# Dummy matmuls that keep the tensor engine busy, and early activation-table loads, around the expert phase of the fp32 adaLN block

A Trainium2 kernel in raw Bass, reviewed for correctness before it was run.

## The reference

~~~python
import numpy as np
import jax
import jax.numpy as jnp
def _softmax(x, axis=-1):
    return jax.nn.softmax(x, axis=axis)
def _gelu(x):
    return jax.nn.gelu(x, approximate=True)
def _silu(x):
    return jax.nn.silu(x)
def _sigmoid(x):
    return jax.nn.sigmoid(x)
def _layernorm(x, axis=-1, eps=1e-05):
    m = jnp.mean(x, axis=axis, keepdims=True)
    v = jnp.var(x, axis=axis, keepdims=True)
    return (x - m) / jnp.sqrt(v + eps)
def _scatter_add(tgt, idx, src, axis=0):
    return tgt.at[idx].add(src)
def _segment_sum(src, seg, n):
    return jax.ops.segment_sum(src, seg, n)
kernel_name = 'mk_adaln_d1_jaxref_r8_2e1930'
def setup_inputs(seed: int=0):
    np.random.seed(seed)
    _w = jnp.asarray
    def _L0_attn_setup():
        import jax, jax.numpy as jnp
        import numpy as np
        B, L, H, I, K, G = (2, 512, 128, 256, 4, 8)
        EPS = 1e-05
        def _layernorm(x, g, b):
            m = x.mean(-1, keepdims=True)
            v = jnp.var(x, axis=-1, keepdims=True)
            return (x - m) * jax.lax.rsqrt(v + EPS) * g + b
        key = jax.random.key(seed)
        ks = jax.random.split(key, 8)
        s = 0.02
        return {'hidden_states': jax.random.normal(ks[0], (B, L, H), jnp.float32), 'in_proj_w': jax.random.normal(ks[1], (2 * I, H), jnp.float32) * s, 'conv_w': jax.random.normal(ks[2], (I, I // G, K), jnp.float32) * s, 'conv_b': jax.random.normal(ks[3], (I,), jnp.float32) * s, 'ln_g': jnp.ones((I,), jnp.float32), 'ln_b': jnp.zeros((I,), jnp.float32), 'fc_w': jax.random.normal(ks[4], (H, I), jnp.float32) * s, 'fc_b': jnp.zeros((H,), jnp.float32), 'cproj_w': jax.random.normal(ks[5], (I, H), jnp.float32) * s, 'cproj_b': jnp.zeros((I,), jnp.float32), 'out_w': jax.random.normal(ks[6], (H, I), jnp.float32) * s}
    _L0_attn_in = _L0_attn_setup()
    def _L0_ffn_setup():
        import jax, jax.numpy as jnp
        import numpy as np
        B, L, D = (4, 256, 128)
        H = 16
        E = 16
        NS = 16
        S = NS // E
        F = 512
        EPS = 1e-05
        def _layernorm(x, g, b):
            mu = jnp.mean(x, axis=-1, keepdims=True)
            var = jnp.mean(jnp.square(x - mu), axis=-1, keepdims=True)
            return (x - mu) * jax.lax.rsqrt(var + EPS) * g + b
        def _mha(q, k, v, Wq, bq, Wk, bk, Wv, bv, Wo, bo):
            Bq, Lq, Dm = q.shape
            dh = Dm // H
            qh = (q @ Wq + bq).reshape(Bq, Lq, H, dh)
            kh = (k @ Wk + bk).reshape(Bq, -1, H, dh)
            vh = (v @ Wv + bv).reshape(Bq, -1, H, dh)
            scores = jnp.einsum('bqhd,bkhd->bhqk', qh, kh) / jnp.asarray(np.sqrt(dh), q.dtype)
            attn = jax.nn.softmax(scores, axis=-1)
            out = jnp.einsum('bhqk,bkhd->bqhd', attn, vh).reshape(Bq, Lq, Dm)
            return out @ Wo + bo
        key = jax.random.key(seed)
        ks = jax.random.split(key, 32)
        s = 0.02
        d = {}
        d['x'] = jax.random.normal(ks[0], (B, L, D), jnp.float32)
        d['slot_query'] = jax.random.normal(ks[1], (1, NS, D), jnp.float32) * 0.01
        for i, nm in enumerate(['d_Wq', 'd_Wk', 'd_Wv', 'd_Wo']):
            d[nm] = jax.random.normal(ks[2 + i], (D, D), jnp.float32) * s
        for nm in ['d_bq', 'd_bk', 'd_bv', 'd_bo']:
            d[nm] = jnp.zeros((D,), jnp.float32)
        for i, nm in enumerate(['c_Wq', 'c_Wk', 'c_Wv', 'c_Wo']):
            d[nm] = jax.random.normal(ks[6 + i], (D, D), jnp.float32) * s
        for nm in ['c_bq', 'c_bk', 'c_bv', 'c_bo']:
            d[nm] = jnp.zeros((D,), jnp.float32)
        d['e_ln_g'] = jnp.ones((E, D), jnp.float32)
        d['e_ln_b'] = jnp.zeros((E, D), jnp.float32)
        d['e_W1'] = jax.random.normal(ks[10], (E, D, F), jnp.float32) * s
        d['e_b1'] = jnp.zeros((E, F), jnp.float32)
        d['e_Wg'] = jax.random.normal(ks[11], (E, D, F), jnp.float32) * s
        d['e_bg'] = jnp.zeros((E, F), jnp.float32)
        d['e_W2'] = jax.random.normal(ks[12], (E, F, D), jnp.float32) * s
        d['e_b2'] = jnp.zeros((E, D), jnp.float32)
        return d
    _L0_ffn_in = _L0_ffn_setup()
    _L0_c = _w((lambda *s: np.random.randn(*s).astype(np.float32) * 0.05)(16, 128))
    _L0_wmod = _w((lambda *s: np.random.randn(*s).astype(np.float32) * 0.05)(128, 6 * 128) * 128 ** (-0.5))
    _d = {'L0_attn_hidden_states': _L0_attn_in['hidden_states'], 'L0_attn_in_proj_w': _L0_attn_in['in_proj_w'], 'L0_attn_conv_w': _L0_attn_in['conv_w'], 'L0_attn_conv_b': _L0_attn_in['conv_b'], 'L0_attn_ln_g': _L0_attn_in['ln_g'], 'L0_attn_ln_b': _L0_attn_in['ln_b'], 'L0_attn_fc_w': _L0_attn_in['fc_w'], 'L0_attn_fc_b': _L0_attn_in['fc_b'], 'L0_attn_cproj_w': _L0_attn_in['cproj_w'], 'L0_attn_cproj_b': _L0_attn_in['cproj_b'], 'L0_attn_out_w': _L0_attn_in['out_w'], 'L0_ffn_slot_query': _L0_ffn_in['slot_query'], 'L0_ffn_d_Wq': _L0_ffn_in['d_Wq'], 'L0_ffn_d_Wk': _L0_ffn_in['d_Wk'], 'L0_ffn_d_Wv': _L0_ffn_in['d_Wv'], 'L0_ffn_d_Wo': _L0_ffn_in['d_Wo'], 'L0_ffn_d_bq': _L0_ffn_in['d_bq'], 'L0_ffn_d_bk': _L0_ffn_in['d_bk'], 'L0_ffn_d_bv': _L0_ffn_in['d_bv'], 'L0_ffn_d_bo': _L0_ffn_in['d_bo'], 'L0_ffn_c_Wq': _L0_ffn_in['c_Wq'], 'L0_ffn_c_Wk': _L0_ffn_in['c_Wk'], 'L0_ffn_c_Wv': _L0_ffn_in['c_Wv'], 'L0_ffn_c_Wo': _L0_ffn_in['c_Wo'], 'L0_ffn_c_bq': _L0_ffn_in['c_bq'], 'L0_ffn_c_bk': _L0_ffn_in['c_bk'], 'L0_ffn_c_bv': _L0_ffn_in['c_bv'], 'L0_ffn_c_bo': _L0_ffn_in['c_bo'], 'L0_ffn_e_ln_g': _L0_ffn_in['e_ln_g'], 'L0_ffn_e_ln_b': _L0_ffn_in['e_ln_b'], 'L0_ffn_e_W1': _L0_ffn_in['e_W1'], 'L0_ffn_e_b1': _L0_ffn_in['e_b1'], 'L0_ffn_e_Wg': _L0_ffn_in['e_Wg'], 'L0_ffn_e_bg': _L0_ffn_in['e_bg'], 'L0_ffn_e_W2': _L0_ffn_in['e_W2'], 'L0_ffn_e_b2': _L0_ffn_in['e_b2'], 'L0_c': _L0_c, 'L0_wmod': _L0_wmod}
    _x0 = _d['L0_attn_hidden_states']
    _d['L0_attn_hidden_states'] = jax.random.normal(jax.random.fold_in(jax.random.key(seed), 1), (16, 256, 128), dtype=_x0.dtype)
    del _x0
    return _d
def reference(L0_attn_hidden_states, L0_attn_in_proj_w, L0_attn_conv_w, L0_attn_conv_b, L0_attn_ln_g, L0_attn_ln_b, L0_attn_fc_w, L0_attn_fc_b, L0_attn_cproj_w, L0_attn_cproj_b, L0_attn_out_w, L0_ffn_slot_query, L0_ffn_d_Wq, L0_ffn_d_Wk, L0_ffn_d_Wv, L0_ffn_d_Wo, L0_ffn_d_bq, L0_ffn_d_bk, L0_ffn_d_bv, L0_ffn_d_bo, L0_ffn_c_Wq, L0_ffn_c_Wk, L0_ffn_c_Wv, L0_ffn_c_Wo, L0_ffn_c_bq, L0_ffn_c_bk, L0_ffn_c_bv, L0_ffn_c_bo, L0_ffn_e_ln_g, L0_ffn_e_ln_b, L0_ffn_e_W1, L0_ffn_e_b1, L0_ffn_e_Wg, L0_ffn_e_bg, L0_ffn_e_W2, L0_ffn_e_b2, L0_c, L0_wmod):
    def _L0_attn_ref(hidden_states, in_proj_w, conv_w, conv_b, ln_g, ln_b, fc_w, fc_b, cproj_w, cproj_b, out_w):
        import jax, jax.numpy as jnp
        import numpy as np
        B, L, H, I, K, G = (2, 512, 128, 256, 4, 8)
        EPS = 1e-05
        def _layernorm(x, g, b):
            m = x.mean(-1, keepdims=True)
            v = jnp.var(x, axis=-1, keepdims=True)
            return (x - m) * jax.lax.rsqrt(v + EPS) * g + b
        p = hidden_states @ in_proj_w.T
        h, gate = (p[..., :I], p[..., I:])
        gate = jax.nn.silu(gate)
        hc = jnp.transpose(h, (0, 2, 1))
        conv = jax.lax.conv_general_dilated(hc, conv_w, window_strides=(1,), padding=[(K - 1, 0)], feature_group_count=G, dimension_numbers=('NCH', 'OIH', 'NCH'))
        conv = conv + conv_b[None, :, None]
        h = jnp.transpose(conv, (0, 2, 1)) * gate
        residual = h
        hn = _layernorm(h, ln_g, ln_b)
        m = jax.nn.silu(hn @ fc_w.T + fc_b) @ cproj_w.T + cproj_b
        h = m + residual
        return h @ out_w.T
    def _L0_ffn_ref(x, slot_query, d_Wq, d_Wk, d_Wv, d_Wo, d_bq, d_bk, d_bv, d_bo, c_Wq, c_Wk, c_Wv, c_Wo, c_bq, c_bk, c_bv, c_bo, e_ln_g, e_ln_b, e_W1, e_b1, e_Wg, e_bg, e_W2, e_b2):
        import jax, jax.numpy as jnp
        import numpy as np
        B, L, D = (4, 256, 128)
        H = 16
        E = 16
        NS = 16
        S = NS // E
        F = 512
        EPS = 1e-05
        def _layernorm(x, g, b):
            mu = jnp.mean(x, axis=-1, keepdims=True)
            var = jnp.mean(jnp.square(x - mu), axis=-1, keepdims=True)
            return (x - mu) * jax.lax.rsqrt(var + EPS) * g + b
        def _mha(q, k, v, Wq, bq, Wk, bk, Wv, bv, Wo, bo):
            Bq, Lq, Dm = q.shape
            dh = Dm // H
            qh = (q @ Wq + bq).reshape(Bq, Lq, H, dh)
            kh = (k @ Wk + bk).reshape(Bq, -1, H, dh)
            vh = (v @ Wv + bv).reshape(Bq, -1, H, dh)
            scores = jnp.einsum('bqhd,bkhd->bhqk', qh, kh) / jnp.asarray(np.sqrt(dh), q.dtype)
            attn = jax.nn.softmax(scores, axis=-1)
            out = jnp.einsum('bhqk,bkhd->bqhd', attn, vh).reshape(Bq, Lq, Dm)
            return out @ Wo + bo
        Bx = x.shape[0]
        q = jnp.broadcast_to(slot_query, (Bx, NS, D))
        o = q + _mha(q, x, x, d_Wq, d_bq, d_Wk, d_bk, d_Wv, d_bv, d_Wo, d_bo)
        os = o.reshape(Bx, E, S, D)
        h = _layernorm(os, e_ln_g[None, :, None, :], e_ln_b[None, :, None, :])
        u = jax.nn.silu(jnp.einsum('besd,edf->besf', h, e_W1) + e_b1[None, :, None, :])
        g = jax.nn.silu(jnp.einsum('besd,edf->besf', h, e_Wg) + e_bg[None, :, None, :])
        y = jnp.einsum('besf,efd->besd', u * g, e_W2) + e_b2[None, :, None, :]
        o = o + y.reshape(Bx, NS, D)
        out = _mha(x, o, o, c_Wq, c_bq, c_Wk, c_bk, c_Wv, c_bv, c_Wo, c_bo)
        return out
    x = L0_attn_hidden_states
    mod = (_silu(L0_c) @ L0_wmod).reshape(L0_c.shape[0], 6, 1, -1)
    sa, ca, ga, sb, cb, gb = (mod[:, 0], mod[:, 1], mod[:, 2], mod[:, 3], mod[:, 4], mod[:, 5])
    ga = (2 * (ga >= 0) - 1) * jnp.maximum(jnp.abs(ga), 0.25)
    gb = (2 * (gb >= 0) - 1) * jnp.maximum(jnp.abs(gb), 0.25)
    h = _layernorm(x, axis=-1) * (1 + ca) + sa
    x = x + ga * _L0_attn_ref(h, L0_attn_in_proj_w, L0_attn_conv_w, L0_attn_conv_b, L0_attn_ln_g, L0_attn_ln_b, L0_attn_fc_w, L0_attn_fc_b, L0_attn_cproj_w, L0_attn_cproj_b, L0_attn_out_w)
    h = _layernorm(x, axis=-1) * (1 + cb) + sb
    x = x + gb * _L0_ffn_ref(h, L0_ffn_slot_query, L0_ffn_d_Wq, L0_ffn_d_Wk, L0_ffn_d_Wv, L0_ffn_d_Wo, L0_ffn_d_bq, L0_ffn_d_bk, L0_ffn_d_bv, L0_ffn_d_bo, L0_ffn_c_Wq, L0_ffn_c_Wk, L0_ffn_c_Wv, L0_ffn_c_Wo, L0_ffn_c_bq, L0_ffn_c_bk, L0_ffn_c_bv, L0_ffn_c_bo, L0_ffn_e_ln_g, L0_ffn_e_ln_b, L0_ffn_e_W1, L0_ffn_e_b1, L0_ffn_e_Wg, L0_ffn_e_bg, L0_ffn_e_W2, L0_ffn_e_b2)
    return x
_drawn_inputs = setup_inputs
def setup_inputs(seed=0):
    import zlib
    import numpy as np
    out = dict(_drawn_inputs(seed))
    spreads = {'L0_attn_ln_g': (1.0, 0.6),
     'L0_attn_ln_b': (0.0, 0.8),
     'L0_attn_fc_b': (0.0, 0.8),
     'L0_attn_cproj_b': (0.0, 0.8),
     'L0_ffn_d_bq': (0.0, 0.8),
     'L0_ffn_d_bk': (0.0, 2.0),
     'L0_ffn_d_bv': (0.0, 0.8),
     'L0_ffn_d_bo': (0.0, 0.8),
     'L0_ffn_c_bq': (0.0, 0.8),
     'L0_ffn_c_bk': (0.0, 2.0),
     'L0_ffn_c_bv': (0.0, 2.0),
     'L0_ffn_c_bo': (0.0, 2.0),
     'L0_ffn_e_ln_g': (1.0, 0.6),
     'L0_ffn_e_ln_b': (0.0, 0.8),
     'L0_ffn_e_b1': (0.0, 0.8),
     'L0_ffn_e_bg': (0.0, 0.8),
     'L0_ffn_e_b2': (0.0, 0.8)}
    factors = {'L0_attn_in_proj_w': 8.0,
     'L0_attn_conv_w': 8.0,
     'L0_attn_conv_b': 8.0,
     'L0_attn_fc_w': 8.0,
     'L0_attn_cproj_w': 8.0,
     'L0_attn_out_w': 6.52,
     'L0_ffn_slot_query': 8.0,
     'L0_ffn_d_Wq': 8.0,
     'L0_ffn_d_Wk': 8.0,
     'L0_ffn_d_Wv': 8.0,
     'L0_ffn_d_Wo': 8.0,
     'L0_ffn_c_Wq': 8.0,
     'L0_ffn_c_Wk': 8.0,
     'L0_ffn_c_Wv': 8.0,
     'L0_ffn_c_Wo': 8.0,
     'L0_ffn_e_W1': 8.0,
     'L0_ffn_e_Wg': 8.0,
     'L0_ffn_e_W2': 8.0}
    for name, (base, spread) in spreads.items():
        noise = np.random.default_rng([zlib.crc32(name.encode()), seed]).standard_normal(out[name].shape)
        drawn = base * np.exp(spread * noise) if base else spread * noise
        out[name] = jnp.asarray(drawn.astype(out[name].dtype))
    for name, factor in factors.items():
        out[name] = (out[name] * factor).astype(out[name].dtype)
    return out
~~~

## The kernel before

This version passed the check below.

Parts that the change does not touch are left out, as marked.

~~~python
from contextlib import ExitStack
import numpy as np
import concourse.bass as bass
from concourse import mybir
F32 = mybir.dt.float32
ALU = mybir.AluOpType
ACT = mybir.ActivationFunctionType
AX_X = mybir.AxisListType.X
P = 128
D = 128
NS = 16
T = 256
TT = T // P
I = 256
IC = I // P
K = 4
CG = 32
G = I // CG
H = 16
DH = D // H
S = 16
HS = H * S
HC = HS // P
HPC = H // HC
F = 512
FC = F // P
Q = 32
EG = P // Q
NG = S // EG
JC = D // HC
EPS = 1e-5
# ... lines 32 to 38 left out
SETUP_PARTS, SETUP_W = columns([
    ("ident", P), ("c_t", NS), ("slot_t", S), ("vec", 17), ("pad", 3), ("w_h", IC * D), ("conv_w", IC * K * CG),
    ("wmod", 6 * D), ("d_wq", D), ("w_gate_t", I), ("mask_j", H), ("mask_r", HPC),
    ("fc_t", IC * D), ("out_t", IC * D), ("cproj", IC * D), ("d_wk_t", D), ("d_wv", D), ("d_wo", D), ("c_wq", D),
    ("c_wo", D)])
SETUP_LOADS = (0, SETUP_PARTS["wmod"][0], SETUP_PARTS["fc_t"][0], SETUP_W)
X_LOADS = (0, 2, 4, 10, NS)
LATE_PARTS, LATE_W = columns([
    ("c_wk", D), ("c_wv", D), ("e_g_t", S), ("e_b_t", S), ("e_b2_t", S)])
VEC = {n: i for i, n in enumerate([
# ... lines 49 to 64 left out
def adaln_block_kernel(nc, x_tok, x_feat, setup_w, late_w, e_w1, e_wg, e_w2, e_b1, e_bg, out):
    ctx = ExitStack()
    with ctx:
        def sb(name, *shape):
            return ctx.enter_context(nc.sbuf_tensor(name, [P, *shape], F32))
        def sem(name):
            return ctx.enter_context(nc.semaphore(name))
# ... lines 72 to 84 left out
                a, b = at[0], at[0] + int(np.prod(shape))
                at[0] = b
                names = " ".join("abc"[:len(shape)])
                return base[:, a:b].rearrange(f"p ({names}) -> p {names}", **dict(zip("abc", shape)))
            return carve
        def part(name):
            a, b = SETUP_PARTS[name]
            return sw[:, a:b]
        def late(name):
            a, b = LATE_PARTS[name]
            return lw[:, a:b]
        def vec(name):
            a = SETUP_PARTS["vec"][0] + VEC[name]
            return sw[:, a:a + 1]
        ident = part("ident")
        conv_w = part("conv_w").rearrange("p (c k o) -> p c k o", c=IC, k=K)
        w_h = part("w_h").rearrange("p (c d) -> p c d", c=IC)
        w_gate = part("w_gate_t").rearrange("p (c d) -> p c d", c=IC)
        fc_t = part("fc_t").rearrange("p (c d) -> p c d", c=IC)
        out_t = part("out_t").rearrange("p (c d) -> p c d", c=IC)
        cproj = part("cproj").rearrange("p (c d) -> p c d", c=IC)
        wmod = part("wmod").rearrange("p (m d) -> p m d", m=6)
        mask_j = part("mask_j")
        mask_r = part("mask_r")
        c_tanh = sb("c_tanh", NS)
        c_silu = sb("c_silu", NS)
        mod = sb("mod", 6, NS)
        gate_sign = sb("gate_sign", 2, NS)
        gate_bias = sb("gate_bias", 2, NS)
        conv_m = sb("conv_m", IC, K, P)
        conv_bh = sb("conv_bh", IC)
        fc_g = sb("fc_g", IC, D)
        fc_c = sb("fc_c", IC, D)
        z_bias = sb("z_bias", 2)
        out_m = sb("out_m", D)
        slot_q = sb("slot_q", S)
        slot_bd = sb("slot_bd", H, S)
        key_q = sb("key_q", HC, P)
        key_b = sb("key_b", HC)
        slot_o = sb("slot_o", S)
        bias_o = sb("bias_o", 3)
        bq8 = sb("bq8", 1)
        means = sb("means", P)
        eps = sb("eps", TT)
        half_neg = sb("half_neg", TT)
        st1, mv1, ve1, rs1 = sb("st1", TT, 6), sb("mv1", TT, 2), sb("ve1", TT), sb("rs1", TT)
        sth, mvh, veh, rsh = sb("sth", TT, 6), sb("mvh", TT, 2), sb("veh", TT), sb("rsh", TT)
        st2, mv2, ve2, rs2 = sb("st2", TT, 6), sb("mv2", TT, 2), sb("ve2", TT), sb("rs2", TT)
        work = sb("work", 4096)
        carve = carver(work)
        n1 = carve(TT, D)
        hn_t = sb("hn_t", K - 1 + T)
        g_tanh = carve(IC, T)
        g_silu2 = carve(IC, T)
        h = carve(IC, T)
        y_s = carve(TT, D)
        z = carve(T)
        z_tanh = carve(T)
        z_silu2 = carve(T)
        out_g = carve(T)
        x1 = carve(T)
        n2 = carve(TT, D)
        h2_t = carve(T)
        q_t = sb("q_t", NS, T)
        val = sb("val", TT, D)
        mx = sb("mx", HC)
        mxb = sb("mxb", HC)
        ebias = sb("ebias", HC)
        prob = sb("prob", HC, T)
        prob_t = sb("prob_t", TT, HS)
        psum = sb("psum", HC)
        rsum = sb("rsum", HC)
        att_m = sb("att_m", HPC, S)
        att_t = sb("att_t", NS, S)
        o_t = sb("o_t", NS, S)
        st3, mv3, ve3, rs3 = sb("st3", 2, 6), sb("mv3", 2, 2), sb("ve3", 2), sb("rs3", 2)
        n3 = sb("n3", 2, D)
        ng3 = sb("ng3", NS, S)
        he_t = sb("he_t", S, Q)
        carve = carver(work)
        ub, gb_, us, gs = (carve(2, F) for _ in range(4))
        ug = conv_bd[:, :, :, :].rearrange("p c k o -> p c (k o)")
        ug_t = conv_m
        ye = sb("ye", 2, D)
        o2_t = sb("o2_t", NS, S)
        k2_t = sb("k2_t", NS, S)
        carve = carver(work)
        q_s = carve(T)
        k2_bd = carve(H, S)
        v2t_bd = carve(H, S)
        v2_t = carve(NS, S)
        v2w = carve(HC, D)
        e2_of = [carve(TT, HS) for _ in range(2)]
        p2 = carve(TT, HS)
        y2g = carve(T)
        mx2 = sb("mx2", TT, H)
        sum2 = sb("sum2", TT, H)
        rsum2 = sb("rsum2", TT, H)
        s2_rows, p2_t = prob, prob_t
        ps = ctx.enter_context(nc.psum_tensor("ps", [P, 8, 512], F32))
        def bank(n, *shape):
            width = int(np.prod(shape))
            v = ps[:, n, 0:width]
            if len(shape) == 2:
                v = v.rearrange("p (a b) -> p a b", a=shape[0])
            return v
        gate_ps = bank(0, IC, T)
        conv_ps = (bank(1, T), ps[:, 5, T:2 * T])
        hT_ps = bank(2, TT, I)
        pT_ps = bank(3, TT, HS)
        s_ps = bank(3, HC, T)
        av_ps = ps[:, 4, T:T + P].rearrange("p (h s) -> p h s", s=S)
        y_ps = bank(4, TT, D)
        out_ps = bank(4, T)
        yT_ps = bank(5, T)
        hn_ps = bank(5, T)
        x1_ps = bank(6, TT, D)
        n2_ps = bank(6, T)
        q_ps = ps[:, 7, 0:T]
        v_ps = ps[:, 7, T:2 * T].rearrange("p (a b) -> p a b", a=TT)
        def by_head(x):
            return x.rearrange("p (h s) -> p h s", s=S)
        s2_ps_of = [bank(0, TT, HS), bank(6, TT, HS)]
        setup_in = [sem(f"setup_in{i}") for i in range(3)]
        x_in_sem = [sem(f"x_in{i}") for i in range(4)]
        xres_in = sem("xres_in")
        late_in = sem("late_in")
        expert_in = sem("expert_in")
        zeroed = sem("zeroed")
        conv_bd_ok = sem("conv_bd_ok")
        conv_m_ok = sem("conv_m_ok")
        mod_ok = sem("mod_ok")
        fc_c_ok = sem("fc_c_ok")
        (c_tanh_ok, c_ready, conv_m_mm, slot_q_mm, mod_mm, fc_g_ok, fc_mean_mm, slot_bd_ok, key_q_mm, out_m_mm,
         bias_mm, dve_chain) = (sem(n) for n in [
             "c_tanh_ok", "c_ready", "conv_m_mm", "slot_q_mm", "mod_mm", "fc_g_ok", "fc_mean_mm", "slot_bd_ok",
             "key_q_mm", "out_m_mm", "bias_mm", "dve_chain"])
        setup_done_dve = sem("setup_done_dve")
        setup_done_act = sem("setup_done_act")
        pool_ready = sem("pool_ready")
        ev = {n: sem(n) for n in [
            "st1_ok", "mv1_ok", "ve1_ok", "rs1_ok", "n1_ok", "hn_mm", "hn_ok", "gate_mm", "gtanh_ok", "gsilu_ok",
            "conv0_mm", "conv_mm", "h_ok", "hT_mm", "y_mm", "sth_ok", "mvh_ok", "veh_ok", "rsh_ok", "ys_ok", "yT_mm", "ztanh_ok",
# ... lines 228 to 242 left out
        FIRST, LAST = -2, NS + 1
        LOOP = (2, NS - 2)
# ... lines 245 to 276 left out
        EXPERT_LOADS = 16 * (2 * EG + 3 * (S // 4))
        @block.gpsimd
        def _(pool):
            nc.gpsimd.memset(conv_bd[:, :, :, :], 0.0).then_inc(zeroed, 1)
            nc.gpsimd.memset(eps[:, :], EPS)
            nc.gpsimd.memset(half_neg[:, :], -0.5)
            nc.gpsimd.memset(hn_t[:, 0:K - 1], 0.0)
            nc.gpsimd.memset(he_t[:, :, :], 0.0)
            nc.gpsimd.memset(means[:, :], 1.0 / I).then_inc(pool_ready, 1)
            def rsqrt(mv, ve, rs, mv_ok, ve_ok, rs_ok, b):
                wait(pool, mv_ok, b + 1)
                nc.gpsimd.tensor_tensor(ve[:, :], mv[:, :, 1], eps[:, :], ALU.add).then_inc(ve_ok, 1)
                wait(pool, ve_ok, b + 1)
                nc.gpsimd.tensor_tensor(rs[:, :], ve[:, :], half_neg[:, :], ALU.pow).then_inc(rs_ok, 1)
# ... lines 291 to 313 left out
            pool.wait_ge(e_chain, 2)
            nc.gpsimd.tensor_tensor(ve3[:, :], mv3[:, :, 1], eps[:, :], ALU.add).then_inc(e_pool, 1)
            pool.wait_ge(e_pool, 1)
            nc.gpsimd.tensor_tensor(rs3[:, :], ve3[:, :], half_neg[:, :], ALU.pow).then_inc(e_pool, 1)
# ... lines 318 to 351 left out
            with pool.Fori(*LOOP2) as t:
                slot2(t, LOOP2[0] % 2)
                slot2(t + 1, (LOOP2[0] + 1) % 2)
            for t in range(LOOP2[1], LAST2 + 1):
                slot2(t, t % 2)
        @block.scalar
        def _(act):
            act.wait_ge(setup_in[0], 16)
            nc.scalar.activation(c_tanh[:, :], part("c_t"), ACT.Tanh, scale=0.5).then_inc(c_tanh_ok, 1)
            for c in range(IC):
                act.wait_ge(conv_m_mm, 1 + c)
                nc.scalar.mul(conv_m[:, c, :, :], bank(1 + c, K, P), 0.5).then_inc(conv_m_ok, 1)
            def modulated(dst, src, scale_at, shift_at, b):
                return nc.scalar.activation(dst, src, ACT.Identity, bias=mod[:, shift_at, bass.ds(b, 1)],
                                            scale=mod[:, scale_at, bass.ds(b, 1)])
            def slot(t):
                if exists(t + 1):
                    wait_alone(act, ev["hn_mm"], t + 2, act_passed)
                    modulated(hn_t[:, K - 1:K - 1 + T], hn_ps, 1, 0, t + 1).then_inc(ev["hn_ok"], 1)
                if exists(t + 1):
                    wait(act, ev["gate_mm"], t + 2)
                    nc.scalar.activation(g_tanh[:, :, :], gate_ps, ACT.Tanh, scale=0.5).then_inc(ev["gtanh_ok"], 1)
                if exists(t):
                    wait(act, ev["rsh_ok"], t + 1)
                    wait(act, ev["y_mm"], t + 1)
                    wait(act, ev["attm_ok"], t - 1)
                    wait(act, ev["yT_mm"], t)
                    for i in range(TT):
                        ins = nc.scalar.activation(y_s[:, i, :], y_ps[:, i, :], ACT.Identity, scale=rsh[:, i:i + 1])
                    ins.then_inc(ev["ys_ok"], 1)
                if exists(t - 1):
                    wait_alone(act, ev["n2_mm"], t, act_passed)
                    modulated(h2_t[:, :], n2_ps, 4, 3, t - 1).then_inc(ev["h2_ok"], 1)
                if exists(t):
                    if first(t):
                        act.wait_ge(setup_done_dve, 1)
                    wait(act, ev["yT_mm"], t + 1)
                    nc.scalar.activation(z[:, :], yT_ps, ACT.Identity, bias=z_bias[:, 0:1])
                    nc.scalar.activation(z_tanh[:, :], yT_ps, ACT.Tanh, bias=z_bias[:, 1:2],
                                         scale=0.5).then_inc(ev["ztanh_ok"], 1)
                if exists(t - 1):
                    wait(act, ev["ebias_ok"], t)
                    for c in range(HC):
                        ins = nc.scalar.activation(prob[:, c, :], s_ps[:, c, :], ACT.Exp, bias=ebias[:, c:c + 1],
                                                   accum_out=psum[:, c:c + 1])
                    ins.then_inc(ev["exp_ok"], 1)
                if exists(t):
                    wait_alone(act, ev["out_mm"], t + 1, act_passed)
                    nc.scalar.activation(out_g[:, :], out_ps, ACT.Identity, bias=gate_bias[:, 0, bass.ds(t, 1)],
                                         scale=mod[:, 2, bass.ds(t, 1)]).then_inc(ev["outg_ok"], 1)
                if exists(t - 1):
                    wait_alone(act, ev["qv_mm"], t, act_passed)
                    nc.scalar.copy(val[:, :, :], v_ps)
                    nc.scalar.activation(q_t[:, bass.ds(t - 1, 1), :].rearrange("p a t -> p (a t)"), q_ps, ACT.Identity,
                                         bias=bq8[:, :], scale=R8).then_inc(ev["qv_ok"], 1)
                if exists(t - 1):
                    wait(act, ev["pT_mm"], t)
                    nc.scalar.copy(prob_t[:, :, :], pT_ps).then_inc(ev["pT_ok"], 1)
            act.wait_ge(mod_ok, 1)
            for t in range(FIRST, 0):
                slot(t)
            act.wait_ge(key_q_mm, 1)
            nc.scalar.copy(key_q[:, :, :], bank(6, HC, P))
            act.wait_ge(out_m_mm, 1)
            nc.scalar.mul(out_m[:, :], bank(7, D), 0.5).then_inc(setup_done_act, 1)
            for t in range(0, LOOP[0]):
                slot(t)
            with act.Fori(*LOOP) as t:
                slot(t)
            for t in range(LOOP[1], LAST + 1):
                slot(t)
            def silus(g):
                act.wait_ge(ub_ok, 2 * g + 1)
                nc.scalar.activation(us[:, g % 2, :], ub[:, g % 2, :], ACT.Silu)
                act.wait_ge(ub_ok, 2 * g + 2)
                if g >= 2:
                    act.wait_ge(ug_ok, g - 1)
                nc.scalar.activation(gs[:, g % 2, :], gb_[:, g % 2, :], ACT.Silu).then_inc(us_ok, 1)
            def hidden_t(g):
                act.wait_ge(ugT_mm, g + 1)
                if g >= 2:
                    act.wait_ge(ye_mm, g - 1)
                nc.scalar.copy(ug_t[:, g % 2, :, :], bank(2, FC, P)).then_inc(ugT_ok, 1)
            def outputs(g):
                act.wait_ge(ye_mm, g + 1)
                nc.scalar.copy(ye[:, g % 2, :], bank(3, D)).then_inc(ye_ok, 1)
            for g in range(NG + 2):
                if g < NG:
                    silus(g)
                if 1 <= g < NG + 1:
                    hidden_t(g - 1)
                if g >= 2:
                    outputs(g - 2)
            halves2 = (("s2_half", "p2_half", "e2_half"), ("s2_ok", "p2_ok", "e2_ok"))
            def queries2(b):
                wait_alone(act, f["s2_mm"], b, act_passed)
                nc.scalar.copy(q_s[:, :], q_t[:, bass.ds(b, 1), :].rearrange("p a t -> p (a t)")
                               ).then_inc(f["qs_ok"], 1)
            def slot2(t, parity):
                if exists(t + 1):
                    queries2(t + 1)
                if exists(t - 3):
                    wait_alone(act, f["y2_mm"], t - 2, act_passed)
                    wait_alone(act, f["xo_ok"], t - 3, act_passed)
                    nc.scalar.activation(y2g[:, :], bank(4, T), ACT.Identity, bias=gate_bias[:, 1, bass.ds(t - 3, 1)],
                                         scale=mod[:, 5, bass.ds(t - 3, 1)]).then_inc(f["y2g_ok"], 1)
                if exists(t - 2):
                    wait(act, f["p2T_mm"], t - 1)
                    wait(act, f["y2_mm"], t - 2)
                    nc.scalar.copy(p2_t[:, :, :], bank(1, HC, T)).then_inc(f["p2T_ok"], 1)
                    wait(act, f["v2w_mm"], t - 1)
                    nc.scalar.copy(v2w[:, :, :], bank(5, HC, D)).then_inc(f["v2w_ok"], 1)
                if exists(t):
                    for i in range(TT):
                        shifted, used, made = halves2[i]
                        wait(act, f[shifted], t + 1)
                        wait(act, f[used], t - 1)
                        nc.scalar.activation(e2_of[parity][:, i, :], s2_rows[:, i, :], ACT.Exp).then_inc(f[made], 1)
            queries2(0)
            for t in range(0, LOOP2[0]):
                slot2(t, t % 2)
            with act.Fori(*LOOP2) as t:
                slot2(t, LOOP2[0] % 2)
                slot2(t + 1, (LOOP2[0] + 1) % 2)
            for t in range(LOOP2[1], LAST2 + 1):
                slot2(t, t % 2)
        @block.tensor
        def _(pe):
            def mm(dst, lhs, rhs, first=True, last=True):
                return nc.tensor.matmul(dst, lhs, rhs, start=first, stop=last)
            def flip(dst, src):
                return nc.tensor.transpose(dst, src, ident)
            pe.wait_ge(conv_bd_ok, IC)
            for c in range(IC):
                mm(ps[:, 1 + c, :], w_h[:, c, :], conv_bd[:, c, :, :]).then_inc(conv_m_mm, 1)
            pe.wait_ge(c_ready, 1)
            pe.wait_ge(setup_in[1], 16)
            for m in range(6):
                ins = mm(ps[:, 0, m * NS:(m + 1) * NS], wmod[:, m, :], c_silu[:, :])
            ins.then_inc(mod_mm, 1)
            mm(bank(7, S), part("d_wq"), part("slot_t")).then_inc(slot_q_mm, 1)
            def norm_to_features(b):
                wait(pe, ev["n1_ok"], b + 1)
                wait(pe, ev["h_ok"], b)
                for i in range(TT):
                    ins = flip(hn_ps[:, i * P:(i + 1) * P], n1[:, i, :])
                ins.then_inc(ev["hn_mm"], 1)
            def gate(b):
                wait(pe, ev["hn_ok"], b + 1)
                wait(pe, ev["gsilu_ok"], b)
                for c in range(IC):
                    ins = mm(gate_ps[:, c, :], w_gate[:, c, :], hn_t[:, K - 1:K - 1 + T])
                ins.then_inc(ev["gate_mm"], 1)
            def conv(b, c, taps):
                if c == 0 and taps[0] == 0:
                    wait(pe, ev["h_ok"], b)
                for k in taps:
                    ins = mm(conv_ps[c], conv_m[:, c, k, :], hn_t[:, k:k + T], k == 0, k == K - 1)
                if taps[-1] == K - 1:
                    ins.then_inc(ev["conv_mm"] if c == IC - 1 else ev["conv0_mm"], 1)
            def inner_to_tokens(b):
                wait(pe, ev["h_ok"], b + 1)
                wait(pe, ev["sth_ok"], b)
                for i in range(TT):
                    for c in range(IC):
                        ins = flip(hT_ps[:, i, c * P:(c + 1) * P], h[:, c, i * P:(i + 1) * P])
                ins.then_inc(ev["hT_mm"], 1)
            def inner_product(b):
                wait(pe, ev["outg_ok"], b)
                for i in range(TT):
                    for c in range(IC):
                        ins = mm(y_ps[:, i, :], h[:, c, i * P:(i + 1) * P], fc_c[:, c, :], c == 0, c == IC - 1)
                ins.then_inc(ev["y_mm"], 1)
            def inner_to_features(b):
# ... lines 526 to 530 left out
            def project_out(b):
# ... lines 532 to 534 left out
                for c in range(IC):
                    mm(out_ps, out_t[:, c, :], h[:, c, :], c == 0, False)
                mm(out_ps, out_m[:, :], z_silu2[:, :], False, True).then_inc(ev["out_mm"], 1)
            def residual_to_tokens(b):
                wait(pe, ev["x1_ok"], b + 1)
# ... lines 540 to 548 left out
            def scores(b):
                wait(pe, ev["h2_ok"], b + 1)
                wait(pe, ev["pT_ok"], b)
                for c in range(HC):
                    ins = mm(s_ps[:, c, :], key_q[:, c, :], h2_t[:, :])
                ins.then_inc(ev["s_mm"], 1)
            def queries_values(b):
                wait(pe, ev["qv_ok"], b)
                mm(q_ps, part("c_wq"), h2_t[:, :])
                for i in range(TT):
                    ins = mm(v_ps[:, i, :], h2_t[:, i * P:(i + 1) * P], part("d_wv"))
                ins.then_inc(ev["qv_mm"], 1)
            def prob_to_tokens(b):
# ... lines 562 to 566 left out
            def attend(b):
                wait(pe, ev["pT_ok"], b + 1)
                wait(pe, ev["qv_ok"], b + 1)
                wait(pe, ev["outg_ok"], b + 2)
                for i in range(TT):
                    for c in range(HC):
                        j = slice(c * JC, (c + 1) * JC)
                        ins = mm(av_ps[j], val[:, i, j], prob_t[:, i, c * P:(c + 1) * P], i == 0, i == TT - 1)
                ins.then_inc(ev["av_mm"], 1)
            def slot(t):
                if exists(t + 1):
                    norm_to_features(t + 1)
                if exists(t):
                    inner_to_tokens(t)
                if exists(t):
                    inner_product(t)
                if exists(t - 2):
                    attend(t - 2)
                if exists(t + 1):
                    gate(t + 1)
                if exists(t + 1):
                    conv(t + 1, 0, range(0, K // 2))
                if exists(t - 1):
                    norm2_to_features(t - 1)
                if exists(t + 1):
                    conv(t + 1, 0, range(K // 2, K))
                if exists(t):
                    inner_to_features(t)
                if exists(t - 1):
                    scores(t - 1)
                if exists(t - 1):
                    queries_values(t - 1)
                if exists(t):
                    project_out(t)
                if exists(t + 1):
                    conv(t + 1, 1, range(0, K // 2))
                if exists(t + 1):
                    conv(t + 1, 1, range(K // 2, K))
                if exists(t):
                    residual_to_tokens(t)
                if exists(t - 1):
                    prob_to_tokens(t - 1)
            pe.wait_ge(conv_m_ok, IC)
            for t in range(FIRST, 0):
                slot(t)
            pe.wait_ge(setup_in[2], 16)
            pe.wait_ge(fc_g_ok, 1)
            pe.wait_ge(pool_ready, 1)
            for c in range(IC):
                ins = mm(bank(3, D), means[:, :], fc_g[:, c, :], c == 0, c == IC - 1)
            ins.then_inc(fc_mean_mm, 1)
            pe.wait_ge(slot_bd_ok, 1)
            mm(bank(6, HS), part("d_wk_t"), slot_bd[:, :, :]).then_inc(key_q_mm, 1)
            for c in range(IC):
                ins = mm(bank(7, D), cproj[:, c, :], out_t[:, c, :], c == 0, c == IC - 1)
            ins.then_inc(out_m_mm, 1)
            pe.wait_ge(fc_c_ok, 1)
            for c in range(IC):
                mm(ps[:, 3, 0:1], fc_t[:, c, :], vec(f"ln_b{c}"), c == 0, c == IC - 1)
            for c in range(IC):
                mm(ps[:, 3, 1:2], out_t[:, c, :], vec(f"cproj_b{c}"), c == 0, c == IC - 1)
            for c in range(HC):
                mm(ps[:, 3, 2 + c:3 + c], slot_bd[:, c * HPC:(c + 1) * HPC, :], vec("d_bk"))
            mm(ps[:, 3, 4:5], part("d_wo"), vec("d_bv"))
            mm(ps[:, 3, 5:6], part("c_wo"), vec("c_bv")).then_inc(bias_mm, 1)
            for t in range(0, LOOP[0]):
                slot(t)
            with pe.Fori(*LOOP) as t:
                slot(t)
            for t in range(LOOP[1], LAST + 1):
                slot(t)
            pe.wait_ge(ev["at_ok"], NS)
            pe.wait_ge(late_in, 16)
            pe.wait_ge(expert_in, EXPERT_LOADS)
            mm(bank(0, NS * S), part("d_wo"), att_t[:, :, :]).then_inc(o_mm, 1)
            pe.wait_ge(o_ok, 1)
            for i in range(2):
                ins = flip(ps[:, 1, i * P:(i + 1) * P], o_t[:, i * NS // 2:(i + 1) * NS // 2, :])
            ins.then_inc(oT_mm, 1)
            pe.wait_ge(e_chain, 3)
            for i in range(2):
                ins = flip(ps[:, 2, i * P:(i + 1) * P], n3[:, i, :])
            ins.then_inc(eT_mm, 1)
            pe.wait_ge(he_ok, 1)
            def hidden(g):
                for n, w in ((4, w1), (6, wg)):
                    if g >= 2:
                        pe.wait_ge(ub_ok, 2 * (g - 2) + (1 if n == 4 else 2))
                    for j in range(EG):
                        ins = mm(ps[Q * j:Q * j + Q, n + g % 2, :], he_t[:, EG * g + j, :], w[:, EG * g + j, :])
                    ins.then_inc(u_mm, 1)
            def hidden_to_rows(g):
                pe.wait_ge(ug_ok, g + 1)
                if g >= 1:
                    pe.wait_ge(ugT_ok, g)
                for k in range(FC):
                    ins = flip(ps[:, 2, k * P:(k + 1) * P], ug[:, g % 2, k * P:(k + 1) * P])
                ins.then_inc(ugT_mm, 1)
            def hidden_product(g):
                pe.wait_ge(ugT_ok, g + 1)
                if g >= 1:
                    pe.wait_ge(ye_ok, g)
                for k in range(FC):
                    for j in range(EG):
                        ins = mm(ps[Q * j:Q * j + Q, 3, 0:D], ug_t[:, g % 2, k, Q * j:Q * j + Q],
                                 w2[:, EG * g + j, k, :], k == 0, k == FC - 1)
                ins.then_inc(ye_mm, 1)
            def to_slots(g):
                pe.wait_ge(ye_ok, g + 1)
                if g >= 2:
                    pe.wait_ge(o2_ok, g - 1)
                flip(ps[:, g % 2, 0:P], ye[:, g % 2, :]).then_inc(yeT_mm, 1)
            for g in range(NG + 3):
                if g < NG:
                    hidden(g)
                if 2 <= g < NG + 2:
                    hidden_product(g - 2)
                if 1 <= g < NG + 1:
                    hidden_to_rows(g - 1)
                if 3 <= g < NG + 3:
                    to_slots(g - 3)
            pe.wait_ge(o2_ok, NG)
            mm(bank(4, NS * S), late("c_wk"), o2_t[:, :, :]).then_inc(k2_mm, 1)
            mm(bank(5, NS * S), late("c_wv"), o2_t[:, :, :]).then_inc(v2_mm, 1)
            def scores2(b, parity):
                wait(pe, f["k2bd_ok"], b + 1)
                wait(pe, f["qs_ok"], b + 1)
                wait(pe, f["s2_ok"], b - 1)
                for i in range(TT):
                    ins = mm(s2_ps_of[parity][:, i, :], q_s[:, i * P:(i + 1) * P], k2_bd[:, :, :])
                ins.then_inc(f["s2_mm"], 1)
            def probs2_to_rows(b):
                wait(pe, f["p2_half"], b + 1)
                wait(pe, f["p2_ok"], b + 1)
                wait(pe, f["p2T_ok"], b)
                for c in range(HC):
                    for i in range(TT):
                        ins = flip(ps[:, 1, c * T + i * P:c * T + (i + 1) * P], p2[:, i, c * P:(c + 1) * P])
                ins.then_inc(f["p2T_mm"], 1)
            def values2(b):
                wait(pe, f["v2bd_ok"], b + 1)
                wait(pe, f["v2w_ok"], b)
                for c in range(HC):
                    ins = mm(ps[:, 5, c * D:(c + 1) * D], v2t_bd[:, c * HPC:(c + 1) * HPC, :], part("c_wo"))
                ins.then_inc(f["v2w_mm"], 1)
            def outputs2(b):
                wait(pe, f["p2T_ok"], b + 1)
                wait(pe, f["v2w_ok"], b + 1)
                wait(pe, f["y2g_ok"], b)
                for c in range(HC):
                    ins = mm(bank(4, T), v2w[:, c, :], p2_t[:, c, :], c == 0, c == HC - 1)
                ins.then_inc(f["y2_mm"], 1)
            def slot2(t, parity):
                if exists(t):
                    scores2(t, parity)
                if exists(t - 3):
                    outputs2(t - 3)
                if exists(t - 2):
                    probs2_to_rows(t - 2)
                    values2(t - 2)
            for t in range(0, LOOP2[0]):
                slot2(t, t % 2)
            with pe.Fori(*LOOP2) as t:
                slot2(t, LOOP2[0] % 2)
                slot2(t + 1, (LOOP2[0] + 1) % 2)
            for t in range(LOOP2[1], LAST2 + 1):
                slot2(t, t % 2)
        @block.vector
        def _(dve):
            v = nc.vector
            links = [0]
            def chain(ins):
                links[0] += 1
                ins.then_inc(dve_chain, 1)
                dve.wait_ge(dve_chain, links[0])
            def over_samples(x):
                return x.unsqueeze(1).broadcast_to([P, NS, S])
            dve.wait_ge(setup_in[0], 16)
            dve.wait_ge(zeroed, 1)
            for c in range(IC):
                for q in range(P // CG):
                    r = slice(q * CG, (q + 1) * CG)
                    ins = v.tensor_copy(conv_bd[r, c, :, r], conv_w[r, c, :, :])
                ins.then_inc(conv_bd_ok, 1)
            dve.wait_ge(c_tanh_ok, 1)
            chain(v.scalar_tensor_tensor(out=c_silu[:, :], in0=c_tanh[:, :], scalar=1.0, in1=part("c_t"),
                                         op0=ALU.add, op1=ALU.mult))
            v.tensor_scalar(c_silu[:, :], c_silu[:, :], 0.5, None, ALU.mult).then_inc(c_ready, 1)
            def more_setup():
                dve.wait_ge(mod_mm, 1)
                chain(v.tensor_copy(mod[:, :, :], bank(0, 6, NS)))
                for m in (1, 4):
                    ins = v.tensor_scalar(mod[:, m, :], mod[:, m, :], 1.0, None, ALU.add)
                ins.then_inc(mod_ok, 1)
                dve.wait_ge(slot_q_mm, 1)
                chain(v.tensor_scalar(slot_q[:, :], bank(7, S), vec("d_bq"), R8, ALU.add, ALU.mult))
                v.tensor_tensor(slot_bd[:, :, :], mask_j.unsqueeze(2).broadcast_to([P, H, S]),
                                slot_q[:, :].unsqueeze(1).broadcast_to([P, H, S]), ALU.mult).then_inc(slot_bd_ok, 1)
                v.tensor_scalar(bq8[:, :], vec("c_bq"), R8, None, ALU.mult)
                for c in range(IC):
                    v.tensor_scalar(conv_bh[:, c:c + 1], vec(f"conv_b{c}"), 0.5, None, ALU.mult)
                for m, n in ((2, 0), (5, 1)):
                    gate_m, sign = mod[:, m, :], gate_sign[:, n, :]
                    chain(v.tensor_scalar(sign, gate_m, -1.0, None, ALU.mult))
                    chain(v.tensor_tensor(gate_bias[:, n, :], sign, gate_m, ALU.max))
                    chain(v.tensor_scalar(sign, gate_m, 0.0, 2.0, ALU.is_ge, ALU.mult))
                    chain(v.tensor_scalar(sign, sign, -1.0, None, ALU.add))
                    chain(v.scalar_tensor_tensor(out=gate_m, in0=gate_bias[:, n, :], scalar=0.25, in1=sign,
                                                 op0=ALU.max, op1=ALU.mult))
                dve.wait_ge(setup_in[2], 16)
                for c in range(IC):
                    ins = v.tensor_scalar(fc_g[:, c, :], fc_t[:, c, :], vec(f"ln_g{c}"), None, ALU.mult)
                ins.then_inc(fc_g_ok, 1)
            def finish_setup():
                dve.wait_ge(fc_mean_mm, 1)
                for c in range(IC):
                    ins = v.tensor_tensor(fc_c[:, c, :], fc_g[:, c, :], bank(3, D), ALU.subtract)
                ins.then_inc(fc_c_ok, 1)
                dve.wait_ge(bias_mm, 1)
                chain(v.tensor_tensor(z_bias[:, 0:1], ps[:, 3, 0:1], vec("fc_b"), ALU.add))
                v.tensor_scalar(z_bias[:, 1:2], z_bias[:, 0:1], 0.5, None, ALU.mult)
                v.tensor_copy(bias_o[:, 0:1], ps[:, 3, 1:2])
                v.tensor_copy(key_b[:, :], ps[:, 3, 2:4])
                v.tensor_tensor(bias_o[:, 1:2], ps[:, 3, 4:5], vec("d_bo"), ALU.add)
                chain(v.tensor_tensor(bias_o[:, 2:3], ps[:, 3, 5:6], vec("c_bo"), ALU.add))
                v.tensor_scalar(slot_o[:, :], part("slot_t"), bias_o[:, 1:2], None, ALU.add)
                v.tensor_scalar(gate_bias[:, 0, :], mod[:, 2, :], bias_o[:, 0:1], None, ALU.mult)
                v.tensor_scalar(gate_bias[:, 1, :], mod[:, 5, :], bias_o[:, 2:3], None,
                                ALU.mult).then_inc(setup_done_dve, 1)
            def stats(st, mv, srcs, st_ok, mv_ok, b):
                for i in range(TT):
                    ins = v.bn_stats(st[:, i, :], srcs[i])
                ins.then_inc(st_ok, 1)
# ... lines 800 to 964 left out
def kernel(**inputs):
# ... lines 966 to 979 left out
    vecs = {
        "conv_b": attn("conv_b"), "ln_g": attn("ln_g"), "ln_b": attn("ln_b"), "cproj_b": attn("cproj_b"),
        "fc_b": attn("fc_b"), "d_bq": ffn("d_bq"), "d_bk": ffn("d_bk"), "d_bv": ffn("d_bv"), "d_bo": ffn("d_bo"),
        "c_bq": ffn("c_bq"), "c_bk": ffn("c_bk"), "c_bv": ffn("c_bv"), "c_bo": ffn("c_bo")}
    vec = np.stack([vecs[n] if n in vecs else vecs[n[:-1]][int(n[-1]) * P:(int(n[-1]) + 1) * P] for n in VEC], 1)
    setup = {
        "ident": np.eye(P, dtype=np.float32), "c_t": a["L0_c"].T, "slot_t": ffn("slot_query")[0].T, "vec": vec,
        "pad": np.zeros((P, 3), np.float32), "wmod": a["L0_wmod"], "w_h": by_rows(w_in[:I]), "w_gate_t": w_in[I:].T,
        "fc_t": by_rows(attn("fc_w").T), "out_t": by_rows(attn("out_w").T), "cproj": by_rows(attn("cproj_w")),
# ... lines 989 to 1007 left out
    args = {k: nc.dram_tensor(k, v.shape, F32, kind="ExternalInput").ap() for k, v in arrays.items()}
    out = nc.dram_tensor("out", (P, NS, T), F32, kind="ExternalOutput").ap()
# ... lines 1010 to 1013 left out
~~~

## The change

The change aims to shorten the stretch between the two pipelined sample loops. `keep_warm(n)` issues n identity matmuls into a scratch region of PSUM wherever the tensor engine would otherwise idle on a semaphore, so that its clock does not drop back. Two one-column activations on `eps`, written to a new `table_load` buffer, bring in the Silu and Exp tables before the real work needs them. No result of the kernel is meant to depend on any of these instructions.

~~~diff
--- before.py
+++ after.py
@@ -152,8 +152,9 @@
         ebias = sb("ebias", HC)
         prob = sb("prob", HC, T)
         prob_t = sb("prob_t", TT, HS)
         psum = sb("psum", HC)
+        table_load = sb("table_load", 1)
         rsum = sb("rsum", HC)
         att_m = sb("att_m", HPC, S)
         att_t = sb("att_t", NS, S)
         o_t = sb("o_t", NS, S)
@@ -419,8 +420,9 @@
             with act.Fori(*LOOP) as t:
                 slot(t)
             for t in range(LOOP[1], LAST + 1):
                 slot(t)
+            nc.scalar.activation(table_load[:, :], eps[:, 0:1], ACT.Silu)
             def silus(g):
                 act.wait_ge(ub_ok, 2 * g + 1)
                 nc.scalar.activation(us[:, g % 2, :], ub[:, g % 2, :], ACT.Silu)
                 act.wait_ge(ub_ok, 2 * g + 2)
@@ -441,8 +443,9 @@
                 if 1 <= g < NG + 1:
                     hidden_t(g - 1)
                 if g >= 2:
                     outputs(g - 2)
+            nc.scalar.activation(table_load[:, :], eps[:, 0:1], ACT.Exp)
             halves2 = (("s2_half", "p2_half", "e2_half"), ("s2_ok", "p2_ok", "e2_ok"))
             def queries2(b):
                 wait_alone(act, f["s2_mm"], b, act_passed)
                 nc.scalar.copy(q_s[:, :], q_t[:, bass.ds(b, 1), :].rearrange("p a t -> p (a t)")
@@ -634,20 +637,27 @@
             with pe.Fori(*LOOP) as t:
                 slot(t)
             for t in range(LOOP[1], LAST + 1):
                 slot(t)
+            def keep_warm(n):
+                for _ in range(n):
+                    mm(bank(7, P), ident, ident)
+            keep_warm(4)
             pe.wait_ge(ev["at_ok"], NS)
             pe.wait_ge(late_in, 16)
             pe.wait_ge(expert_in, EXPERT_LOADS)
             mm(bank(0, NS * S), part("d_wo"), att_t[:, :, :]).then_inc(o_mm, 1)
+            keep_warm(4)
             pe.wait_ge(o_ok, 1)
             for i in range(2):
                 ins = flip(ps[:, 1, i * P:(i + 1) * P], o_t[:, i * NS // 2:(i + 1) * NS // 2, :])
             ins.then_inc(oT_mm, 1)
+            keep_warm(12)
             pe.wait_ge(e_chain, 3)
             for i in range(2):
                 ins = flip(ps[:, 2, i * P:(i + 1) * P], n3[:, i, :])
             ins.then_inc(eT_mm, 1)
+            keep_warm(5)
             pe.wait_ge(he_ok, 1)
             def hidden(g):
                 for n, w in ((4, w1), (6, wg)):
                     if g >= 2:
@@ -655,15 +665,18 @@
                     for j in range(EG):
                         ins = mm(ps[Q * j:Q * j + Q, n + g % 2, :], he_t[:, EG * g + j, :], w[:, EG * g + j, :])
                     ins.then_inc(u_mm, 1)
             def hidden_to_rows(g):
+                keep_warm(6 if g == 0 else 1)
                 pe.wait_ge(ug_ok, g + 1)
                 if g >= 1:
                     pe.wait_ge(ugT_ok, g)
                 for k in range(FC):
                     ins = flip(ps[:, 2, k * P:(k + 1) * P], ug[:, g % 2, k * P:(k + 1) * P])
                 ins.then_inc(ugT_mm, 1)
             def hidden_product(g):
+                if g >= 2:
+                    keep_warm(4)
                 pe.wait_ge(ugT_ok, g + 1)
                 if g >= 1:
                     pe.wait_ge(ye_ok, g)
                 for k in range(FC):
@@ -684,8 +697,9 @@
                 if 1 <= g < NG + 1:
                     hidden_to_rows(g - 1)
                 if 3 <= g < NG + 3:
                     to_slots(g - 3)
+            keep_warm(2)
             pe.wait_ge(o2_ok, NG)
             mm(bank(4, NS * S), late("c_wk"), o2_t[:, :, :]).then_inc(k2_mm, 1)
             mm(bank(5, NS * S), late("c_wv"), o2_t[:, :, :]).then_inc(v2_mm, 1)
             def scores2(b, parity):
@@ -724,8 +738,10 @@
                 if exists(t - 2):
                     probs2_to_rows(t - 2)
                     values2(t - 2)
             for t in range(0, LOOP2[0]):
+                if t <= 2:
+                    keep_warm(5)
                 slot2(t, t % 2)
             with pe.Fori(*LOOP2) as t:
                 slot2(t, LOOP2[0] % 2)
                 slot2(t + 1, (LOOP2[0] + 1) % 2)
~~~

## The check

The check is the build for the chip, then a run in the instruction-level simulator with its race detector on. The run must end, and the outputs must be finite and agree with the reference within bounds. The ways it can end:

A. it passes
B. a data race: two accesses to the same memory (SBUF, PSUM or DRAM) that nothing orders, a PSUM bank conflict among them
C. a semaphore race: a wait that different increments can meet, or an increment or clear that is not ordered with a wait and can change what the wait sees
D. deadlock or hang: instructions wait on each other for ever, whether the build finds the cycle, the simulator stops, or the run times out
E. NaN or inf turns up in an output or on the way
F. wrong values: finite, but they differ from the reference by more than the check allows
G. a read of memory that was never written or still holds another tile's data, or an access out of bounds
H. the build refuses the kernel: no space, an operand or instruction that the hardware rules do not allow, or a check of the builder such as low-precision accumulation
I. the chip stops the program with an error

## The review, before the run

**Main risk: `keep_warm` writes bank 7.** Each call runs `mm(bank(7, P), ident, ident)`. That is `ps[:, 7, 0:128]` on all partitions, with `start=True`, no wait and no increment. Every call site therefore needs bank 7 to be dead.

- **After the first loop, `keep_warm(4)`.** Bank 7 held `q_ps` and `v_ps`, which ScalarE reads before it increments `qv_ok`. The last slot on PE (t = 17) runs `attend(15)`, which waits for `qv_ok` at 16. Both reads are finished. Safe.
- **After `o_mm`, `oT_mm` and `eT_mm` (4, 12, 5).** The visible work here uses banks 0, 1 and 2. Bank 7 is idle. Safe.
- **Inside the expert loop.** `hidden(g)` runs `for n, w in ((4, w1), (6, wg))` and writes `ps[Q * j:Q * j + Q, n + g % 2, :]`. For odd g the gate projection fills all 512 columns of bank 7. It is live until VectorE copies it out with bias into `gb_` and raises `ub_ok` to 2g+2.

**Trip g = 1 of the PE loop.**
- `hidden(0)` has raised `u_mm` to 2. `hidden(1)` fills bank 5 (`u_mm` 3) and bank 7 (`u_mm` 4).
- The same trip then calls `hidden_to_rows(0)`. Its new first line is `keep_warm(6 if g == 0 else 1)`, placed before `pe.wait_ge(ug_ok, g + 1)`.
- Six matmuls go straight into bank 7, columns 0–127.
- VectorE may read bank 7 once `u_mm` reaches 4, which happens before those six writes. PE does not wait for `ub_ok` at 4 before making them.
- Nothing orders these writes with VectorE's read. The wait for `ug_ok` at 1 comes only after these writes.

The Trainium skill's PSUM page says that a TensorE write and a VectorE read on the same bank and quadrant at once is a collision. This pair can be exactly that.

If the writes land first, `start=True` overwrites rather than adds. The first 128 gate columns of experts 4–7 then become rows of the identity. So the values would be wrong as well, but the race is met during the run and the comparison only comes afterwards.

**The pattern repeats.**
- At trip 2, `hidden_to_rows(1)` writes bank 7 once more before waiting for `ug_ok` at 2. `hidden(2)` only waited for `ub_ok` at 1 and 2.
- At trip 3, `hidden(3)` refills bank 7 after `ub_ok` reaches 4, and `hidden_to_rows(2)` stamps on it.
- At trip 4, `hidden_product(2)` adds four more writes and `hidden_to_rows(3)` one, before the wait for group 3.

**Second phase.** Scores use banks 0 and 6. The others are 1, 4 and 5. By then `ug_ok` at NG implies that every gate read is done. The visible code leaves bank 7 free, so `keep_warm(2)` and the three `keep_warm(5)` calls look harmless.

**Table loads.**
- `eps` is written by GpSimd before the `means` memset that raises `pool_ready`. PE waits for `pool_ready` before `key_q_mm`, and ScalarE waits for `key_q_mm`, so the read is ordered.
- `table_load` is written only by ScalarE and read by nobody. The two writes are separated by the whole expert exchange.
- The two functions give finite values at 1e-5.

**Counts, build and hang.** No increment or wait was added, so semaphore targets are unchanged and no cycle appears. The operands are fp32 [128,128] into one bank. `ident` was already in use by `flip`. `table_load` adds one fp32 column, which is unlikely to exhaust SBUF.

**Least trusted place:** `keep_warm` at the head of `hidden_to_rows`, against the VectorE read of the odd groups' gate bank.

Chances: A 3%, B 87%, C 1%, D 1%, E 1%, F 5%, G 1%, H 1%, I 0%.

Forecast: B

## The result

The version failed with a data race.

~~~text
PsumBankConflict: PSUM bank conflict (core 0): DVE READ(ps) and the earlier PE WRITE(ps) both use PSUM bank 7, partitions 0-31, and nothing orders them: the earlier instruction is PE instruction #746 and engine DVE is only synchronized with PE instructions through #740. Two engines may not access one 2048-byte PSUM bank within the same 32-partition quadrant at the same time, reads included and whether or not their bytes overlap (here partitions 0-127 on PE and 0-127 on DVE): the bank is one single-ported RAM per partition and the hardware does not arbitrate. On trn2 the NEFF runs to completion and NRT reports TRAINIUM_NC_ERROR_TYPE_PSUM_COLLISION (NRT_EXEC_COMPLETED_WITH_ERR, code 1004), a colliding read can return corrupted data and a colliding Activation or DVE write is mostly dropped; measured for every pairing of a PE write, an Activation read or write and a DVE read or write in one block, clean across quadrants and across banks. Order the two with a semaphore wait, or put them on different banks. (neuron-cc's scheduler fences such pairs, in a pass concourse does not run; Tile serializes the accesses to each PSUM bank.)
Prior Instruction I-1167 :  PE Matmult out=[dt.float32@ps_set+3584:[[4096, 128], [1, 128]]] in=[dt.float32@sw_set:[[3276, 128], [1, 128]], dt.float32@sw_set:[[3276, 128], [1, 128]]] start_tensor_calc=True stop_tensor_calc=True tile_size=(128, 128) tile_position=(0, 0) 
Current Instruction I-1879 : DVE TensorTensor wait:S[u_mm]>=4 out=[dt.float32@work_set+1536:[[4096, 128], [1, 512]]] in=[dt.float32@ps_set+3584:[[4096, 128], [1, 512]], dt.float32@x_in_set+2560:[[4096, 128], [1, 512]]] op=AluOpType.add  update:S[ub_ok]++1
~~~

## The repair

A later version passed the same check. Against the failing version:

~~~diff
--- before.py
+++ after.py
@@ -632,21 +632,21 @@
                 mm(ps[:, 3, 2 + c:3 + c], slot_bd[:, c * HPC:(c + 1) * HPC, :], vec("d_bk"))
             mm(ps[:, 3, 4:5], part("d_wo"), vec("d_bv"))
             mm(ps[:, 3, 5:6], part("c_wo"), vec("c_bv")).then_inc(bias_mm, 1)
             for t in range(0, LOOP[0]):
                 slot(t)
             with pe.Fori(*LOOP) as t:
                 slot(t)
             for t in range(LOOP[1], LAST + 1):
                 slot(t)
-            def keep_warm(n):
+            def keep_warm(n, b=7):
                 for _ in range(n):
-                    mm(bank(7, P), ident, ident)
+                    mm(bank(b, P), ident, ident)
             keep_warm(4)
             pe.wait_ge(ev["at_ok"], NS)
             pe.wait_ge(late_in, 16)
             pe.wait_ge(expert_in, EXPERT_LOADS)
             mm(bank(0, NS * S), part("d_wo"), att_t[:, :, :]).then_inc(o_mm, 1)
             keep_warm(4)
             pe.wait_ge(o_ok, 1)
             for i in range(2):
                 ins = flip(ps[:, 1, i * P:(i + 1) * P], o_t[:, i * NS // 2:(i + 1) * NS // 2, :])
@@ -660,31 +660,31 @@
             pe.wait_ge(he_ok, 1)
             def hidden(g):
                 for n, w in ((4, w1), (6, wg)):
                     if g >= 2:
                         pe.wait_ge(ub_ok, 2 * (g - 2) + (1 if n == 4 else 2))
                     for j in range(EG):
                         ins = mm(ps[Q * j:Q * j + Q, n + g % 2, :], he_t[:, EG * g + j, :], w[:, EG * g + j, :])
                     ins.then_inc(u_mm, 1)
             def hidden_to_rows(g):
-                keep_warm(6 if g == 0 else 1)
-                pe.wait_ge(ug_ok, g + 1)
                 if g >= 1:
                     pe.wait_ge(ugT_ok, g)
+                keep_warm(6 if g == 0 else 1, 2)
+                pe.wait_ge(ug_ok, g + 1)
                 for k in range(FC):
                     ins = flip(ps[:, 2, k * P:(k + 1) * P], ug[:, g % 2, k * P:(k + 1) * P])
                 ins.then_inc(ugT_mm, 1)
             def hidden_product(g):
-                if g >= 2:
-                    keep_warm(4)
-                pe.wait_ge(ugT_ok, g + 1)
                 if g >= 1:
                     pe.wait_ge(ye_ok, g)
+                if g >= 2:
+                    keep_warm(3, 3)
+                pe.wait_ge(ugT_ok, g + 1)
                 for k in range(FC):
                     for j in range(EG):
                         ins = mm(ps[Q * j:Q * j + Q, 3, 0:D], ug_t[:, g % 2, k, Q * j:Q * j + Q],
                                  w2[:, EG * g + j, k, :], k == 0, k == FC - 1)
                 ins.then_inc(ye_mm, 1)
             def to_slots(g):
                 pe.wait_ge(ye_ok, g + 1)
                 if g >= 2:
                     pe.wait_ge(o2_ok, g - 1)
~~~

## Which parts matter

Each of these was run through the same check:

- only the part of the repair at lines 641 to 643 (from `def keep_warm(n):`) of the failing version: failed with a data race, as before
- the repair without its part at lines 669 to 673 (from `keep_warm(6 if g == 0 else 1)`) of the failing version: failed with a data race, as before
- the repair without its part at lines 677 to 682 (from `if g >= 2:`) of the failing version: passed the check

## Why

**The fault.** The first line of `hidden_to_rows`, `keep_warm(6 if g == 0 else 1)`, runs identity matmuls into `bank(7, P)` with no wait in front of them. Bank 7 is also an output of `hidden(g)`: for `n, w` = `6, wg`, the destination is `ps[Q * j:Q * j + Q, n + g % 2, :]`, which is bank 7 when g is odd.

**Order on PE.** Trip 0 runs only `hidden(0)` and raises `u_mm` to 2. Trip 1 runs `hidden(1)`, whose gate half fills bank 7 and raises `u_mm` to 4. Next in that trip comes `hidden_to_rows(0)`, which issues six matmuls into bank 7 before `pe.wait_ge(ug_ok, g + 1)`.

**The tool's numbers.** The VectorE instruction waits for `u_mm` at 4, so it is ordered after the last gate matmul of `hidden(1)`. That fits "synchronized with PE instructions through #740". The six warm-up matmuls follow directly as #741 to #746, and the message names #746.

The addresses agree. `ps_set+3584` is 7 × 512, the start of bank 7. `work_set+1536` is row 1 of `gb_`, which starts at 1024. `ub_ok` reaches 4 with that read, and PE had not waited for that value. The message lists the PE write as the earlier of the two; in that order columns 0–127 are already overwritten (`start=True`) when VectorE comes to read them.

**Which trips are exposed.** On trip 2, `hidden_product(0)` waits for `ugT_ok` at 1 before `hidden_to_rows(1)` starts. ScalarE raises that in `hidden_t(0)`, after `silus(1)` has waited for `ub_ok` at 4. So the trip-2 write is ordered. On trip 4, `hidden_product(2)` likewise waits for `ugT_ok` at 3, which lies behind `ub_ok` at 8, before `hidden_to_rows(3)`. Trip 3 is like trip 1: nothing visible orders the write in `hidden_to_rows(2)` with the read of group 3's gate. The run stopped before reaching it.

**The repair.** The needed part is in `hidden_to_rows`: the warm-up matmuls go to bank 2, and the `ugT_ok` wait moves ahead of them. Without this part the check fails as before.

Bank 2 belongs to this step. Its previous contents are read by `hidden_t`, which raises `ugT_ok`. For g = 0 the bank last held the `n3` transposes, after which PE passed `pe.wait_ge(he_ok, 1)`; that `he_ok` lies behind their read is inferred, since the reader's lines are not printed, and the passing run agrees. The four `flip` calls then overwrite whatever the warm-up left. The new place is really ordered, so this is a cure and does not merely silence the check. The warm-up still comes before the `ug_ok` wait.

The new parameter `b=7` only lets the call name a bank. Alone it fails as before.

The `hidden_product` part (bank 3, three matmuls instead of four, the `ye_ok` wait moved up) is not needed: the repair without it passes. Its old bank-7 writes on trip 4 come after PE has waited for `ug_ok` at 3. If VectorE reads group 3's gate before it makes `ug` for group 2, that wait orders them. The VectorE lines are not printed, so this is an inference.

**Not settled.** The failing run ended at the conflict, so it shows no wrong output values. No run tried the bank change without the moved wait.

## On a chip

Yes: the Trainium skill's PSUM page says that a TensorE write and a VectorE read of one bank and quadrant at the same time raise `PSUM_COLLISION` (status 1004) and that the colliding read mostly gets wrong data. Even without an overlap in time, the code lets `start=True` replace the first 128 gate columns of group 1 by identity rows before VectorE reads them. No chip run of this kernel is shown.

## The review in hindsight

The forecast was right. The deciding step was to expand `n + g % 2` to bank 7 for the odd gate groups and follow trip 1: "Six matmuls go straight into bank 7, columns 0–127", with no wait for `ub_ok` at 4. The tool names exactly that pair.

The section "The pattern repeats" claimed too much. For trip 2 it said "`hidden(2)` only waited for `ub_ok` at 1 and 2" and left out `hidden_product(0)`, which runs between the two in the same trip. That call waits for `ugT_ok` at 1, and ScalarE reaches `hidden_t(0)` only after `silus(1)` has waited for `ub_ok` at 4. So that write was ordered, and so was the one in `hidden_to_rows(3)` on trip 4, by the same chain through `hidden_product(2)`.

The four writes of `hidden_product(2)` were listed there too, and the run that kept them in bank 7 passed. Of the repeats, the write of `hidden_to_rows(2)` on trip 3 remains as one that no printed wait orders; for the four of `hidden_product(2)` the order is the inference given above.

## What to carry to other kernels

An instruction whose result nobody wants still writes its destination. When filler work goes into a PSUM bank, expand every bank index such as `n + g % 2` over the trips, and check at each call site that no other engine still has to read or write that bank and that no accumulation group is open in it. A filler placed before a wait is not covered by that wait; here it was made safe by a bank the step itself overwrites next, behind the wait for that bank's last reader. When listing further exposed trips, follow waits through the other engines as well, since an indirect chain can already order the pair.
